# LSTM over a 256-step sequence with a residual add to its input

A Trainium2 kernel in raw Bass, and a series of changes to it. Each change is traced through the code, then its result is given.

The kernel runs 256 LSTM steps as 32 blocks of eight steps and adds the hidden state to `x`. The tensor engine transposes a block of `x` into `xT_ps`, projects it into `proj_ps`, and for each step opens the gate banks with `inject` (`start=True`) and adds the product with `hT` in `recur`. The scalar engine copies `xT_ps` to `xT` and takes every Tanh (sigmoids are tanh of half the argument), while the vector engine forms the products, the cell state, the hidden rows, their transposes and the residual sum. The sync engine loads `x_rows` and `xy` and stores the results; the gpsimd engine builds `ident` and `pick`. `gates_ps` alternates between two sets of three PSUM banks, and engines are ordered by named semaphores whose counts rise with the step or block number.

## The reference

~~~python
import numpy as np
import jax
import jax.numpy as jnp
def _softmax(x, axis=-1):
    return jax.nn.softmax(x, axis=axis)
def _gelu(x):
    return jax.nn.gelu(x, approximate=True)
def _silu(x):
    return jax.nn.silu(x)
def _sigmoid(x):
    return jax.nn.sigmoid(x)
def _layernorm(x, axis=-1, eps=1e-05):
    m = jnp.mean(x, axis=axis, keepdims=True)
    v = jnp.var(x, axis=axis, keepdims=True)
    return (x - m) / jnp.sqrt(v + eps)
def _scatter_add(tgt, idx, src, axis=0):
    return tgt.at[idx].add(src)
def _segment_sum(src, seg, n):
    return jax.ops.segment_sum(src, seg, n)
kernel_name = 'mk_cond_resid_d1_seqx_r4_b29770'
def setup_inputs(seed: int=0):
    np.random.seed(seed)
    _w = jnp.asarray
    def _rec_inputs():
        import jax
        import jax.numpy as jnp
        _rk = jax.random.key(seed)
        x = -0.000125 + 0.9999 * jax.random.normal(jax.random.fold_in(_rk, 1), (8, 256, 256), jnp.float32)
        _lenS = 256 - jax.random.randint(jax.random.fold_in(_rk, 7), (8,), 0, max(1, 256 // 4) + 1, jnp.int32)
        _lenS2 = 256 - jax.random.randint(jax.random.fold_in(_rk, 8), (8,), 0, max(1, 256 // 4) + 1, jnp.int32)
        cond_1024 = -0.00493535 + 1.00056 * jax.random.normal(jax.random.fold_in(_rk, 11), (8, 256), jnp.float32)
        return (x, cond_1024)
    x, cond_1024 = _rec_inputs()
    def _L0_cond_setup():
        import jax, jax.numpy as jnp
        import numpy as np
        def _lstm(x, h0, Wx, Wh, b):
            H = h0.shape[1]
            xW = jnp.einsum('ntd,dk->ntk', x, Wx) + b
            c0 = jnp.zeros_like(h0)
            def step(carry, xw_t):
                prev_h, prev_c = carry
                a = xw_t + prev_h @ Wh
                i = jax.nn.sigmoid(a[:, :H])
                f = jax.nn.sigmoid(a[:, H:2 * H])
                o = jax.nn.sigmoid(a[:, 2 * H:3 * H])
                g = jnp.tanh(a[:, 3 * H:])
                next_c = f * prev_c + i * g
                next_h = o * jnp.tanh(next_c)
                return ((next_h, next_c), next_h)
            _, hs = jax.lax.scan(step, (h0, c0), jnp.swapaxes(xW, 0, 1))
            return jnp.swapaxes(hs, 0, 1)
        key = jax.random.key(seed)
        k_x, k_h0, k_wx, k_wh = jax.random.split(key, 4)
        N, T, D, H = (64, 128, 256, 256)
        x = jax.random.normal(k_x, (N, T, D), dtype=jnp.float32)
        h0 = jax.random.normal(k_h0, (N, H), dtype=jnp.float32)
        Wx = jax.random.normal(k_wx, (D, 4 * H), dtype=jnp.float32) / jnp.sqrt(jnp.float32(D))
        Wh = jax.random.normal(k_wh, (H, 4 * H), dtype=jnp.float32) / jnp.sqrt(jnp.float32(H))
        b = jnp.zeros((4 * H,), dtype=jnp.float32)
        return {'x': x, 'h0': h0, 'Wx': Wx, 'Wh': Wh, 'b': b}
    _L0_cond_all = _L0_cond_setup()
    _L0_cond_in = {k: v for k, v in _L0_cond_all.items() if k in ('Wx', 'Wh', 'b')}
    del _L0_cond_all
    return {'x': x, 'cond_1024': cond_1024, 'L0_cond_Wx': _L0_cond_in['Wx'], 'L0_cond_Wh': _L0_cond_in['Wh'], 'L0_cond_b': _L0_cond_in['b']}
def reference(x, cond_1024, L0_cond_Wx, L0_cond_Wh, L0_cond_b):
    import jax
    import jax.numpy as jnp
    def _L0_cond_ref(x, h0, Wx, Wh, b):
        import jax, jax.numpy as jnp
        import numpy as np
        def _lstm(x, h0, Wx, Wh, b):
            H = h0.shape[1]
            xW = jnp.einsum('ntd,dk->ntk', x, Wx) + b
            c0 = jnp.zeros_like(h0)
            def step(carry, xw_t):
                prev_h, prev_c = carry
                a = xw_t + prev_h @ Wh
                i = jax.nn.sigmoid(a[:, :H])
                f = jax.nn.sigmoid(a[:, H:2 * H])
                o = jax.nn.sigmoid(a[:, 2 * H:3 * H])
                g = jnp.tanh(a[:, 3 * H:])
                next_c = f * prev_c + i * g
                next_h = o * jnp.tanh(next_c)
                return ((next_h, next_c), next_h)
            _, hs = jax.lax.scan(step, (h0, c0), jnp.swapaxes(xW, 0, 1))
            return jnp.swapaxes(hs, 0, 1)
        return _lstm(x, h0, Wx, Wh, b)
    x = x + _L0_cond_ref(x, cond_1024, L0_cond_Wx, L0_cond_Wh, L0_cond_b)
    return x
_drawn_inputs = setup_inputs
def setup_inputs(seed=0):
    import zlib
    import numpy as np
    out = dict(_drawn_inputs(seed))
    spreads = {'L0_cond_b': (0.0, 0.1)}
    factors = {'cond_1024': 4.727}
    for name, (base, spread) in spreads.items():
        noise = np.random.default_rng([zlib.crc32(name.encode()), seed]).standard_normal(out[name].shape)
        drawn = base * np.exp(spread * noise) if base else spread * noise
        out[name] = jnp.asarray(drawn.astype(out[name].dtype))
    for name, factor in factors.items():
        out[name] = (out[name] * factor).astype(out[name].dtype)
    return out
~~~

## The kernel

This version passes the check below.

~~~python
from contextlib import ExitStack
import concourse.bass as bass
from concourse import mybir
F32 = mybir.dt.float32
ALU = mybir.AluOpType
ACT = mybir.ActivationFunctionType
def lstm_residual_kernel(nc, x, cond, Wx, Wh, b, out):
    N, T, D = x.shape
    HID = cond.shape[1]
    P = 128
    NG = 4
    U = 32
    NQ = P // U
    NC = HID // P
    COLS = NG * NC * U
    IFG = 3 * U
    PARTS = [slice(0, IFG), slice(IFG, 2 * IFG), slice(2 * IFG, COLS)]
    GATE_AT = [0, U, 2 * IFG, 2 * U]
    GATE_STEP = [IFG, IFG, U, IFG]
    BLOCK = 8
    NBLK = T // BLOCK
    ROWS = N * BLOCK
    assert D == HID and NC == 2 and NC * ROWS == P and T % BLOCK == 0
    x_blocks = x.rearrange("n (k t) d -> k n t d", t=BLOCK)
    x_quads = x.rearrange("n (k t) (g j) -> k g n t j", t=BLOCK, g=NQ)
    out_quads = out.rearrange("n (k t) (g j) -> k g n t j", t=BLOCK, g=NQ)
    with ExitStack() as ctx:
        def sb(name, shape, dt=F32):
            return ctx.enter_context(nc.sbuf_tensor(name, shape, dt))
        def pb(name):
            return ctx.enter_context(nc.psum_tensor(name, [P, 512], F32))
        def sem(name):
            return ctx.enter_context(nc.semaphore(name))
        wx_in = sb("wx_in", [P, NC, NG * HID])
        wh_in = sb("wh_in", [P, NC, NG * HID])
        wx = sb("wx", [P, NC, NQ, COLS])
        wh = sb("wh", [P, NC, NQ, COLS])
        b_all = sb("b_all", [P, NG * HID])
        bias = sb("bias", [P, 2, COLS])
        ident = sb("ident", [P, P])
        pick = sb("pick", [P, BLOCK, 2, N])
        x_rows = sb("x_rows", [ROWS, D])
        xT = sb("xT", [P, NC, ROWS])
        xproj = sb("xproj", [P, 2, COLS])
        h_rows = sb("h_rows", [P, BLOCK, NC, U])
        h0_rows = sb("h0_rows", [P, NC, U])
        hT = sb("hT", [P, NC, U])
        xy = sb("xy", [P, BLOCK, NC, U])
        gates = sb("gates", [P, 2, NC, 4 * U])
        tanh_o = sb("tanh_o", [P, NC, U])
        products = sb("products", [P, NC, 2 * U])
        tanh_c = sb("tanh_c", [P, NC, U])
        gates_ps = [[pb(f"gates_ps{k}{part}") for part in range(len(PARTS))] for k in range(2)]
        proj_ps = pb("proj_ps")
        xT_ps = pb("xT_ps")
        def c_ps(s, c):
            return gates_ps[s % 2][c][:, IFG:IFG + U]
        wx_loaded = sem("wx_loaded")
        wh_loaded = sem("wh_loaded")
        b_loaded = sem("b_loaded")
        h0_loaded = sem("h0_loaded")
        x_loaded = sem("x_loaded")
        xy_loaded = sem("xy_loaded")
        y_stored = sem("y_stored")
        zeros_set = sem("zeros_set")
        ps_zeroed = sem("ps_zeroed")
        ident_set = sem("ident_set")
        pick_set = sem("pick_set")
        wx_scaled = sem("wx_scaled")
        wh_scaled = sem("wh_scaled")
        bias_set = sem("bias_set")
        h0_scaled = sem("h0_scaled")
        x_turned = sem("x_turned")
        xT_ready = sem("xT_ready")
        proj_done = sem("proj_done")
        proj_ready = sem("proj_ready")
        injected = sem("injected")
        ifg_done = [sem(f"ifg_done{c}") for c in range(NC)]
        o_done = sem("o_done")
        tanh_done = [sem(f"tanh_done{c}") for c in range(NC)]
        products_done = [sem(f"products_done{c}") for c in range(NC)]
        c_kept = sem("c_kept")
        c_ready = [sem(f"c_ready{c}") for c in range(NC)]
        tanh_c_done = [sem(f"tanh_c_done{c}") for c in range(NC)]
        h_rows_done = [sem(f"h_rows_done{c}") for c in range(NC)]
        hT_ready = [sem(f"hT_ready{c}") for c in range(NC)]
        y_ready = sem("y_ready")
        block = ctx.enter_context(nc.Block())
        @block.sync
        def _(sp):
            def load_x(k):
                sp.dma_start(x_rows[:, :], x_blocks[k]).then_inc(x_loaded, 16)
            def load_xy(k):
                for g in range(NQ):
                    sp.dma_start(xy[U * g:U * g + N, :, :, :].rearrange("p t c u -> p t (c u)"),
                                 x_quads[k, g]).then_inc(xy_loaded, 16)
            def store_y(k):
                sp.wait_ge(y_ready, 2 * k + 2)
                for g in range(NQ):
                    sp.dma_start(out_quads[k, g],
                                 xy[U * g:U * g + N, :, :, :].rearrange("p t c u -> p t (c u)")).then_inc(y_stored, 16)
            load_x(0)
            sp.dma_start(wx_in[:, :, :], Wx.rearrange("(c p) k -> p c k", p=P)).then_inc(wx_loaded, 16)
            sp.dma_start(b_all[:, :], b.partition_broadcast(P)).then_inc(b_loaded, 16)
            sp.wait_ge(zeros_set, 3)
            for g in range(NQ):
                sp.dma_start(h0_rows[U * g:U * g + N, :, :].rearrange("p c u -> p (c u)"),
                             cond[:, 2 * U * g:2 * U * (g + 1)]).then_inc(h0_loaded, 16)
            load_xy(0)
            for k in (1, 2):
                sp.wait_ge(x_turned, k)
                load_x(k)
            def swap_xy(k):
                store_y(k)
                sp.wait_ge(y_stored, 16 * NQ * (k + 1))
                load_xy(k + 1)
            with sp.Fori(0, NBLK - 3) as k:
                swap_xy(k)
                sp.wait_ge(x_turned, k + 3)
                load_x(k + 3)
            with sp.Fori(NBLK - 3, NBLK - 1) as k:
                swap_xy(k)
            store_y(NBLK - 1)
            sp.wait_ge(y_stored, 16 * NQ * NBLK)
        @block.gpsimd
        def _(pool):
            nc.gpsimd.memset(ident[:, :], 0.0).then_inc(ident_set, 1)
            pool.wait_ge(ident_set, 1)
            nc.gpsimd.affine_select(out=ident[:, :], in_=ident[:, :], compare_op=ALU.not_equal, fill=1.0,
                                    base=0, pattern=[[-1, P]], channel_multiplier=1).then_inc(ident_set, 1)
            pool.wait_ge(ident_set, 2)
            for hi in range(2):
                nc.gpsimd.tensor_copy(pick[:, :, hi, :],
                                      ident[:, ROWS * hi:ROWS * (hi + 1)].rearrange("p (n t) -> p t n", n=N)
                                      ).then_inc(pick_set, 1)
        def gate_columns(w, q):
            a, d = GATE_AT[q], GATE_STEP[q]
            if d == U:
                return w[..., a:a + 2 * U].rearrange("... (c u) -> ... c u", c=NC)
            return w[..., 0:NC * d].rearrange("... (c d) -> ... c d", c=NC)[..., a:a + U]
        def scaled(w_out, w_in, c, q):
            return (gate_columns(w_out[:, c, :, :], q),
                    w_in[:, c, HID * q:HID * (q + 1)].rearrange("p (g c u) -> p g c u", g=NQ, c=NC))
        WX_SCALE = [0.5, 0.5, 0.5, 1.0]
        WH_SCALE = [0.25, 0.25, 0.25, 0.5]
        @block.scalar
        def _(act):
            for g in range(NQ):
                act.dma_start(wh_in[U * g:U * (g + 1), :, :],
                              Wh[2 * U * g:2 * U * (g + 1), :].rearrange("(c u) k -> u c k", c=NC)).then_inc(wh_loaded, 16)
            def copy_xT(k):
                act.wait_ge(x_turned, k + 1)
                nc.scalar.copy(xT[:, :, :], xT_ps[:, 0:NC * ROWS].rearrange("p (c r) -> p c r", c=NC)
                               ).then_inc(xT_ready, 1)
            copy_xT(0)
            act.wait_ge(wx_loaded, 16)
            for q in range(NG):
                nc.scalar.mul(*scaled(wx, wx_in, 1, q), WX_SCALE[q]).then_inc(wx_scaled, 1)
            act.wait_ge(wh_loaded, 16 * NQ)
            for q in range(NG):
                nc.scalar.mul(*scaled(wh, wh_in, 1, q), WH_SCALE[q]).then_inc(wh_scaled, 1)
            def step(k, s):
                t = BLOCK * k + s
                for c in range(NC):
                    act.wait_ge(ifg_done[c], t + 1)
                    nc.scalar.activation(gates[:, s % 2, c, 0:IFG], gates_ps[s % 2][c][:, 0:IFG],
                                         ACT.Tanh).then_inc(tanh_done[c], 1)
                act.wait_ge(o_done, t + 1)
                nc.scalar.activation(tanh_o[:, :, :], gates_ps[s % 2][2][:, 0:NC * U].rearrange("p (c u) -> p c u", c=NC),
                                     ACT.Tanh)
                for c in range(NC):
                    act.wait_ge(c_ready[c], t + 1)
                    nc.scalar.activation(tanh_c[:, c, :], c_ps(s, c), ACT.Tanh, scale=0.5).then_inc(tanh_c_done[c], 1)
            copy_xT(1)
            with act.Fori(0, NBLK - 2) as k:
                for s in range(BLOCK):
                    if s == BLOCK - 1:
                        copy_xT(k + 2)
                    step(k, s)
            with act.Fori(NBLK - 2, NBLK) as k:
                for s in range(BLOCK):
                    step(k, s)
        @block.vector
        def _(dve):
            def copy_proj(k, gg):
                nc.vector.tensor_tensor(xproj[:, gg, :], proj_ps[:, COLS * gg:COLS * (gg + 1)], bias[:, gg, :],
                                        ALU.add).then_inc(proj_ready, 1)
            def add_x(k, part):
                steps_of = slice(BLOCK // 2 * part, BLOCK // 2 * (part + 1))
                xv = xy[:, steps_of, :, :].rearrange("p t c u -> p (t c u)")
                nc.vector.scalar_tensor_tensor(out=xv, in0=h_rows[:, steps_of, :, :].rearrange("p t c u -> p (t c u)"),
                                               scalar=0.5, in1=xv, op0=ALU.mult, op1=ALU.add).then_inc(y_ready, 1)
            def add_up(c, to):
                return nc.vector.scalar_tensor_tensor(out=to, in0=products[:, c, U:2 * U], scalar=0.5,
                                                      in1=products[:, c, 0:U], op0=ALU.mult, op1=ALU.add)
            def step(k, s):
                t = BLOCK * k + s
                def multiply(c):
                    G = gates[:, s % 2, c, :]
                    dve.wait_ge(tanh_done[c], t + 1)
                    nc.vector.scalar_tensor_tensor(out=products[:, c, :], in0=G[:, 0:2 * U], scalar=1.0,
                                                   in1=G[:, 2 * U:4 * U], op0=ALU.add, op1=ALU.mult
                                                   ).then_inc(products_done[c], 1)
                def new_c(c):
                    dve.wait_ge(products_done[c], t + 1)
                    add_up(c, c_ps(s, c)).then_inc(c_ready[c], 1)
                def keep_c(c):
                    add_up(c, gates[:, (s + 1) % 2, c, 3 * U:4 * U]).then_inc(c_kept, 1)
                def hidden(c):
                    dve.wait_ge(tanh_c_done[c], t + 1)
                    nc.vector.scalar_tensor_tensor(out=h_rows[:, s, c, :], in0=tanh_o[:, c, :], scalar=1.0,
                                                   in1=tanh_c[:, c, :], op0=ALU.add, op1=ALU.mult
                                                   ).then_inc(h_rows_done[c], 1)
                def turn(c):
                    dve.wait_ge(h_rows_done[c], t + 1)
                    nc.vector.transpose(hT[:, c, :], h_rows[:, s, c, :]).then_inc(hT_ready[c], 1)
                multiply(0)
                new_c(0)
                multiply(1)
                keep_c(0)
                new_c(1)
                hidden(0)
                keep_c(1)
                turn(0)
                hidden(1)
                turn(1)
            def steps(k, last=False):
                for s in range(BLOCK):
                    step(k, s)
                    if s == BLOCK // 2:
                        dve.wait_ge(xy_loaded, 16 * NQ * (k + 1))
                        add_x(k, 0)
                    if s == BLOCK - 2 and not last:
                        dve.wait_ge(proj_done, k + 2)
                        dve.wait_ge(injected, BLOCK * (k + 1))
                        copy_proj(k + 1, 0)
                        copy_proj(k + 1, 1)
                    if s == BLOCK - 1:
                        dve.wait_ge(h_rows_done[1], BLOCK * (k + 1))
                        add_x(k, 1)
            nc.vector.memset(h0_rows[:, :, :], 0.0).then_inc(zeros_set, 1)
            nc.vector.memset(xy[:, :, :, :], 0.0).then_inc(zeros_set, 1)
            nc.vector.memset(gates[:, 0, :, 3 * U:4 * U], 0.0).then_inc(zeros_set, 1)
            for k in range(2):
                for bank in gates_ps[k]:
                    nc.vector.memset(bank[:, 0:IFG], 0.0).then_inc(ps_zeroed, 1)
            dve.wait_ge(b_loaded, 16)
            for hi in range(2):
                part = slice(ROWS * hi, ROWS * (hi + 1))
                for q in range(NG):
                    at = HID * q + 4 * U * hi
                    nc.vector.tensor_scalar(gate_columns(bias[part, :, :], q),
                                            b_all[part, at:at + 4 * U].rearrange("p (g c u) -> p g c u", g=2, c=NC),
                                            WX_SCALE[q], None, ALU.mult).then_inc(bias_set, 1)
            dve.wait_ge(h0_loaded, 16 * NQ)
            nc.vector.tensor_scalar(h0_rows[:, :, :], h0_rows[:, :, :], 2.0, None, ALU.mult).then_inc(h0_scaled, 1)
            dve.wait_ge(h0_scaled, 1)
            for c in range(NC):
                nc.vector.transpose(hT[:, c, :], h0_rows[:, c, :]).then_inc(hT_ready[c], 1)
            dve.wait_ge(wx_loaded, 16)
            for q in range(NG):
                nc.vector.tensor_scalar(*scaled(wx, wx_in, 0, q), WX_SCALE[q], None, ALU.mult).then_inc(wx_scaled, 1)
            dve.wait_ge(wh_loaded, 16 * NQ)
            for q in range(NG):
                nc.vector.tensor_scalar(*scaled(wh, wh_in, 0, q), WH_SCALE[q], None, ALU.mult).then_inc(wh_scaled, 1)
            dve.wait_ge(bias_set, 2 * NG)
            dve.wait_ge(proj_done, 1)
            copy_proj(0, 0)
            copy_proj(0, 1)
            dve.wait_ge(zeros_set, 3)
            with dve.Fori(0, NBLK - 1) as k:
                steps(k)
            steps(NBLK - 1, last=True)
        @block.tensor
        def _(pe):
            def turn_x():
                for c in range(NC):
                    last = nc.tensor.transpose(xT_ps[:, c * ROWS:(c + 1) * ROWS], x_rows[:, c * P:(c + 1) * P],
                                               ident[0:ROWS, 0:ROWS])
                last.then_inc(x_turned, 1)
            PIECES = [(gg, at, c) for gg in range(2) for at in (0, COLS // 2) for c in range(NC)]
            assert len(PIECES) == BLOCK
            def project(piece):
                gg, at, c = PIECES[piece]
                for hi in range(2):
                    last = nc.tensor.matmul(proj_ps[ROWS * hi:ROWS * (hi + 1), COLS * gg + at:COLS * gg + at + COLS // 2],
                                            xT[:, c, :], wx[:, c, 2 * hi + gg, at:at + COLS // 2],
                                            start=(piece == 0), stop=(c == NC - 1), skip_group_check=True)
                if piece == BLOCK - 1:
                    last.then_inc(proj_done, 1)
            def bank(s, g, part, a, z):
                return gates_ps[s % 2][part][U * g:U * g + N, a:z]
            def inject(s):
                for part, cols in enumerate(PARTS):
                    for g in range(NQ):
                        last = nc.tensor.matmul(bank(s, g, part, 0, cols.stop - cols.start), pick[:, s, g // 2, :], xproj[:, g % 2, cols],
                                                start=True, stop=False, skip_group_check=True)
                last.then_inc(injected, 1)
            def recur(s, c, part, a=0, z=None):
                at = PARTS[part].start
                z = z or PARTS[part].stop - at
                for g in range(NQ):
                    last = nc.tensor.matmul(bank(s, g, part, a, z), hT[:, c, 0:N], wh[:, c, g, at + a:at + z],
                                            start=False, stop=(c == NC - 1), skip_group_check=True)
                return last
            def steps(k, ahead):
                for s in range(BLOCK):
                    t = BLOCK * k + s
                    pe.wait_ge(hT_ready[0], t + 1)
                    recur(s, 0, 0)
                    recur(s, 0, 1, 0, IFG // 2)
                    pe.wait_ge(hT_ready[1], t + 1)
                    recur(s, 1, 0).then_inc(ifg_done[0], 1)
                    recur(s, 0, 1, IFG // 2, IFG)
                    recur(s, 1, 1).then_inc(ifg_done[1], 1)
                    recur(s, 0, 2)
                    recur(s, 1, 2).then_inc(o_done, 1)
                    if s < BLOCK - 1:
                        if s == BLOCK - 2 and ahead == 2:
                            pe.wait_ge(x_loaded, 16 * (k + 3))
                        inject(s + 1)
                        if ahead:
                            project(s + 1)
                        if s == BLOCK - 2 and ahead == 2:
                            turn_x()
                    elif ahead:
                        pe.wait_ge(proj_ready, 2 * (k + 2))
                        if ahead == 2:
                            pe.wait_ge(xT_ready, k + 3)
                        inject(0)
                        if ahead == 2:
                            project(0)
            pe.wait_ge(ident_set, 2)
            pe.wait_ge(x_loaded, 16)
            turn_x()
            pe.wait_ge(xT_ready, 1)
            pe.wait_ge(wx_scaled, NC * NG)
            for piece in range(BLOCK):
                project(piece)
            pe.wait_ge(x_loaded, 32)
            turn_x()
            pe.wait_ge(pick_set, 2)
            pe.wait_ge(ps_zeroed, 2 * len(PARTS))
            pe.wait_ge(proj_ready, 2)
            inject(0)
            pe.wait_ge(xT_ready, 2)
            project(0)
            pe.wait_ge(wh_scaled, NC * NG)
            with pe.Fori(0, NBLK - 2) as k:
                steps(k, 2)
            steps(NBLK - 2, 1)
            steps(NBLK - 1, 0)
_INS = ['x', 'cond_1024', 'L0_cond_Wx', 'L0_cond_Wh', 'L0_cond_b']
_OUTS = [((8, 256, 256), 'float32')]
def kernel(**inputs):
    import numpy as _np
    import concourse.bacc as _bacc
    from concourse import mybir as _mybir
    from concourse.bass_utils import run_bass_kernel_spmd as _run
    nc = _bacc.Bacc("TRN2", target_bir_lowering=False, num_devices=1)
    arrays, args = {}, []
    for name in _INS:
        a = _np.ascontiguousarray(inputs[name])
        arrays[f"in_{name}_dram"] = a
        args.append(nc.dram_tensor(f"in_{name}_dram", a.shape, _mybir.dt.from_np(a.dtype), kind="ExternalInput").ap())
    for i, (shape, dtype) in enumerate(_OUTS):
        dt = _mybir.dt.from_np(_np.dtype(dtype))
        args.append(nc.dram_tensor(f"out_{i}_dram", shape, dt, kind="ExternalOutput").ap())
    lstm_residual_kernel(nc, *args)
    r = _run(nc, [arrays], core_ids=[0])
    got = tuple(r.results[0][f"out_{i}_dram"] for i in range(len(_OUTS)))
    return got[0]
~~~

## The check

Each version is built for the chip and then run in the instruction-level simulator with its race detector on. The run must end, and the outputs must be finite and agree with the reference within bounds. A version can fail by a data race (a PSUM bank conflict among them), a semaphore race, a deadlock, NaN or inf, wrong values, a read of memory that it has not written, or a refusal by the build. The simulator fills memory that was never written with NaN and refuses most reads of bytes that still belong to an earlier tile.

## Change 1, to the kernel above

~~~diff
--- before.py
+++ after.py
@@ -182,6 +182,10 @@
                     step(k, s)
         @block.vector
         def _(dve):
+            def copy_xT(k):
+                dve.wait_ge(x_turned, k + 1)
+                nc.vector.tensor_copy(xT[:, :, :], xT_ps[:, 0:NC * ROWS].rearrange("p (c r) -> p c r", c=NC)
+                                      ).then_inc(xT_ready, 1)
             def copy_proj(k, gg):
                 nc.vector.tensor_tensor(xproj[:, gg, :], proj_ps[:, COLS * gg:COLS * (gg + 1)], bias[:, gg, :],
                                         ALU.add).then_inc(proj_ready, 1)
@@ -190,43 +194,31 @@
                 xv = xy[:, steps_of, :, :].rearrange("p t c u -> p (t c u)")
                 nc.vector.scalar_tensor_tensor(out=xv, in0=h_rows[:, steps_of, :, :].rearrange("p t c u -> p (t c u)"),
                                                scalar=0.5, in1=xv, op0=ALU.mult, op1=ALU.add).then_inc(y_ready, 1)
-            def add_up(c, to):
-                return nc.vector.scalar_tensor_tensor(out=to, in0=products[:, c, U:2 * U], scalar=0.5,
-                                                      in1=products[:, c, 0:U], op0=ALU.mult, op1=ALU.add)
-            def step(k, s):
+            def state(k, s, c):
                 t = BLOCK * k + s
-                def multiply(c):
-                    G = gates[:, s % 2, c, :]
-                    dve.wait_ge(tanh_done[c], t + 1)
-                    nc.vector.scalar_tensor_tensor(out=products[:, c, :], in0=G[:, 0:2 * U], scalar=1.0,
-                                                   in1=G[:, 2 * U:4 * U], op0=ALU.add, op1=ALU.mult
-                                                   ).then_inc(products_done[c], 1)
-                def new_c(c):
-                    dve.wait_ge(products_done[c], t + 1)
-                    add_up(c, c_ps(s, c)).then_inc(c_ready[c], 1)
-                def keep_c(c):
-                    add_up(c, gates[:, (s + 1) % 2, c, 3 * U:4 * U]).then_inc(c_kept, 1)
-                def hidden(c):
-                    dve.wait_ge(tanh_c_done[c], t + 1)
-                    nc.vector.scalar_tensor_tensor(out=h_rows[:, s, c, :], in0=tanh_o[:, c, :], scalar=1.0,
-                                                   in1=tanh_c[:, c, :], op0=ALU.add, op1=ALU.mult
-                                                   ).then_inc(h_rows_done[c], 1)
-                def turn(c):
-                    dve.wait_ge(h_rows_done[c], t + 1)
-                    nc.vector.transpose(hT[:, c, :], h_rows[:, s, c, :]).then_inc(hT_ready[c], 1)
-                multiply(0)
-                new_c(0)
-                multiply(1)
-                keep_c(0)
-                new_c(1)
-                hidden(0)
-                keep_c(1)
-                turn(0)
-                hidden(1)
-                turn(1)
+                G = gates[:, s % 2, c, :]
+                dve.wait_ge(tanh_done[c], t + 1)
+                nc.vector.scalar_tensor_tensor(out=products[:, c, :], in0=G[:, 0:2 * U], scalar=1.0,
+                                               in1=G[:, 2 * U:4 * U], op0=ALU.add, op1=ALU.mult).then_inc(products_done[c], 1)
+                dve.wait_ge(products_done[c], t + 1)
+                nc.vector.scalar_tensor_tensor(out=gates[:, (s + 1) % 2, c, 3 * U:4 * U], in0=products[:, c, U:2 * U],
+                                               scalar=0.5, in1=products[:, c, 0:U], op0=ALU.mult,
+                                               op1=ALU.add).then_inc(c_ready[c], 1)
+            def hidden(k, s, c):
+                t = BLOCK * k + s
+                dve.wait_ge(tanh_c_done[c], t + 1)
+                nc.vector.scalar_tensor_tensor(out=h_rows[:, s, c, :], in0=tanh_o[:, c, :], scalar=1.0,
+                                               in1=tanh_c[:, c, :], op0=ALU.add, op1=ALU.mult).then_inc(h_rows_done[c], 1)
+                dve.wait_ge(h_rows_done[c], t + 1)
+                nc.vector.transpose(hT[:, c, :], h_rows[:, s, c, :]).then_inc(hT_ready[c], 1)
             def steps(k, last=False):
                 for s in range(BLOCK):
-                    step(k, s)
+                    for c in range(NC):
+                        state(k, s, c)
+                    for c in range(NC):
+                        hidden(k, s, c)
+                    if s == 0 and not last:
+                        copy_xT(k + 1)
                     if s == BLOCK // 2:
                         dve.wait_ge(xy_loaded, 16 * NQ * (k + 1))
                         add_x(k, 0)
~~~

The vector engine now writes the cell state once, into `gates`, raising `c_ready` there, and gains its own `copy_xT`, called after step 0 of each block but the last. Two things are to be checked: whether the `c_ps(s, c)` that the scalar engine's Tanh reads holds the step's new state, and whether each turned block is copied into `xT` and counted in `xT_ready` exactly once.

`c_ps(s, c)` is `gates_ps[s % 2][c][:, IFG:IFG + U]`, columns 96 to 127, and the removed `new_c` was its writer. The writers left for `gates_ps[0][0]` are `nc.vector.memset(bank[:, 0:IFG], 0.0)`, `inject` and `recur`. Part 0 is 96 columns wide, so all three stay in columns 0 to 95. `state` puts the new state into `gates` and raises `c_ready[0]` to 1. In step 0 the scalar engine's wait passes, and its Tanh reads columns 96 to 127 of a bank where they were never written. On a chip it would take leftover bytes as the state.

The scalar engine keeps `copy_xT(0)`, `copy_xT(1)` and 30 trips of `copy_xT(k + 2)`, 32 copies in all. The vector engine adds copies 1 to 31, so `xT_ready` is offered 63 increments for 32 turned blocks. This is a second fault, met later: the vector engine's first copy follows `hidden(k, s, c)`, which waits for `tanh_c_done[c]`, raised by that same Tanh. The unwritten read comes first.

Verdict: it reads memory that it has not written, or goes out of bounds.

Result: the version read memory that it had not written, or went out of bounds.

~~~text
RuntimeError: Attempt to read data for psum tensor gates_ps00 (id: 1) accessed memory that's uninitialized
~~~

## Change 2, to the kernel above

~~~diff
--- before.py
+++ after.py
@@ -35,7 +35,7 @@
         wh_in = sb("wh_in", [P, NC, NG * HID])
         wx = sb("wx", [P, NC, NQ, COLS])
         wh = sb("wh", [P, NC, NQ, COLS])
-        b_all = sb("b_all", [P, NG * HID])
+        b_all = sb("b_all", [P, NG, 4 * U])
         bias = sb("bias", [P, 2, COLS])
         ident = sb("ident", [P, P])
         pick = sb("pick", [P, BLOCK, 2, N])
@@ -55,7 +55,7 @@
         xT_ps = pb("xT_ps")
         def c_ps(s, c):
             return gates_ps[s % 2][c][:, IFG:IFG + U]
-        wx_loaded = sem("wx_loaded")
+        wx_loaded = [sem(f"wx_loaded{c}") for c in range(NC)]
         wh_loaded = sem("wh_loaded")
         b_loaded = sem("b_loaded")
         h0_loaded = sem("h0_loaded")
@@ -100,8 +100,12 @@
                     sp.dma_start(out_quads[k, g],
                                  xy[U * g:U * g + N, :, :, :].rearrange("p t c u -> p t (c u)")).then_inc(y_stored, 16)
             load_x(0)
-            sp.dma_start(wx_in[:, :, :], Wx.rearrange("(c p) k -> p c k", p=P)).then_inc(wx_loaded, 16)
-            sp.dma_start(b_all[:, :], b.partition_broadcast(P)).then_inc(b_loaded, 16)
+            for g in range(NQ):
+                sp.dma_start(wh_in[U * g:U * (g + 1), :, :],
+                             Wh[2 * U * g:2 * U * (g + 1), :].rearrange("(c u) k -> u c k", c=NC)).then_inc(wh_loaded, 16)
+            for hi in range(2):
+                sp.dma_start(b_all[ROWS * hi:ROWS * (hi + 1), :, :],
+                             b.rearrange("(q h j) -> h q j", q=NG, h=2)[hi].partition_broadcast(ROWS)).then_inc(b_loaded, 16)
             sp.wait_ge(zeros_set, 3)
             for g in range(NQ):
                 sp.dma_start(h0_rows[U * g:U * g + N, :, :].rearrange("p c u -> p (c u)"),
@@ -141,24 +145,24 @@
         def scaled(w_out, w_in, c, q):
             return (gate_columns(w_out[:, c, :, :], q),
                     w_in[:, c, HID * q:HID * (q + 1)].rearrange("p (g c u) -> p g c u", g=NQ, c=NC))
+        WX_BY_ACT = [(1, 0), (1, 1)]
+        WH_BY_ACT = [(1, 0), (1, 1), (1, 2)]
         WX_SCALE = [0.5, 0.5, 0.5, 1.0]
         WH_SCALE = [0.25, 0.25, 0.25, 0.5]
         @block.scalar
         def _(act):
-            for g in range(NQ):
-                act.dma_start(wh_in[U * g:U * (g + 1), :, :],
-                              Wh[2 * U * g:2 * U * (g + 1), :].rearrange("(c u) k -> u c k", c=NC)).then_inc(wh_loaded, 16)
+            for c in range(NC):
+                act.dma_start(wx_in[:, c, :], Wx[P * c:P * (c + 1), :]).then_inc(wx_loaded[c], 16)
             def copy_xT(k):
                 act.wait_ge(x_turned, k + 1)
                 nc.scalar.copy(xT[:, :, :], xT_ps[:, 0:NC * ROWS].rearrange("p (c r) -> p c r", c=NC)
                                ).then_inc(xT_ready, 1)
-            copy_xT(0)
-            act.wait_ge(wx_loaded, 16)
-            for q in range(NG):
-                nc.scalar.mul(*scaled(wx, wx_in, 1, q), WX_SCALE[q]).then_inc(wx_scaled, 1)
+            act.wait_ge(wx_loaded[1], 16)
+            for c, q in WX_BY_ACT:
+                nc.scalar.mul(*scaled(wx, wx_in, c, q), WX_SCALE[q]).then_inc(wx_scaled, 1)
             act.wait_ge(wh_loaded, 16 * NQ)
-            for q in range(NG):
-                nc.scalar.mul(*scaled(wh, wh_in, 1, q), WH_SCALE[q]).then_inc(wh_scaled, 1)
+            for c, q in WH_BY_ACT:
+                nc.scalar.mul(*scaled(wh, wh_in, c, q), WH_SCALE[q]).then_inc(wh_scaled, 1)
             def step(k, s):
                 t = BLOCK * k + s
                 for c in range(NC):
@@ -244,25 +248,31 @@
             for k in range(2):
                 for bank in gates_ps[k]:
                     nc.vector.memset(bank[:, 0:IFG], 0.0).then_inc(ps_zeroed, 1)
-            dve.wait_ge(b_loaded, 16)
+            dve.wait_ge(x_turned, 1)
+            nc.vector.tensor_copy(xT[:, :, :], xT_ps[:, 0:NC * ROWS].rearrange("p (c r) -> p c r", c=NC)
+                                  ).then_inc(xT_ready, 1)
+            def scale_rest(w_out, w_in, c, factors, others, done):
+                for q in range(NG):
+                    if (c, q) not in others:
+                        nc.vector.tensor_scalar(*scaled(w_out, w_in, c, q), factors[q], None, ALU.mult).then_inc(done, 1)
+            for c in range(NC):
+                dve.wait_ge(wx_loaded[c], 16)
+                scale_rest(wx, wx_in, c, WX_SCALE, WX_BY_ACT, wx_scaled)
+            dve.wait_ge(b_loaded, 32)
             for hi in range(2):
                 part = slice(ROWS * hi, ROWS * (hi + 1))
                 for q in range(NG):
-                    at = HID * q + 4 * U * hi
                     nc.vector.tensor_scalar(gate_columns(bias[part, :, :], q),
-                                            b_all[part, at:at + 4 * U].rearrange("p (g c u) -> p g c u", g=2, c=NC),
+                                            b_all[part, q, :].rearrange("p (g c u) -> p g c u", g=2, c=NC),
                                             WX_SCALE[q], None, ALU.mult).then_inc(bias_set, 1)
             dve.wait_ge(h0_loaded, 16 * NQ)
             nc.vector.tensor_scalar(h0_rows[:, :, :], h0_rows[:, :, :], 2.0, None, ALU.mult).then_inc(h0_scaled, 1)
             dve.wait_ge(h0_scaled, 1)
             for c in range(NC):
                 nc.vector.transpose(hT[:, c, :], h0_rows[:, c, :]).then_inc(hT_ready[c], 1)
-            dve.wait_ge(wx_loaded, 16)
-            for q in range(NG):
-                nc.vector.tensor_scalar(*scaled(wx, wx_in, 0, q), WX_SCALE[q], None, ALU.mult).then_inc(wx_scaled, 1)
             dve.wait_ge(wh_loaded, 16 * NQ)
-            for q in range(NG):
-                nc.vector.tensor_scalar(*scaled(wh, wh_in, 0, q), WH_SCALE[q], None, ALU.mult).then_inc(wh_scaled, 1)
+            for c in range(NC):
+                scale_rest(wh, wh_in, c, WH_SCALE, WH_BY_ACT, wh_scaled)
             dve.wait_ge(bias_set, 2 * NG)
             dve.wait_ge(proj_done, 1)
             copy_proj(0, 0)
@@ -330,9 +340,14 @@
                         inject(0)
                         if ahead == 2:
                             project(0)
+            def warm_up(count):
+                for _ in range(count):
+                    nc.tensor.matmul(proj_ps[0:U, 0:P], ident[:, 0:U], ident[:, :], start=True, stop=True)
             pe.wait_ge(ident_set, 2)
+            warm_up(7)
             pe.wait_ge(x_loaded, 16)
             turn_x()
+            warm_up(12)
             pe.wait_ge(xT_ready, 1)
             pe.wait_ge(wx_scaled, NC * NG)
             for piece in range(BLOCK):
~~~

The weight and bias loads are rearranged, scaling is redivided between the scalar and vector engines, the vector engine makes the first `xT` copy, and `warm_up` matmuls write into `proj_ps`. Two things are to be checked: whether `project` accumulates nothing that `warm_up` left in `proj_ps`, and whether each slice of `wx` and `wh` is scaled once, after its load, before `wx_scaled` and `wh_scaled` release its readers.

`warm_up` leaves values and set bits in partitions 0 to 31, columns 0 to 127 of `proj_ps`, which is one bank. `project(0)` follows it in the tensor engine's stream, and its two matmuls, with `start=(piece == 0)`, cover partitions 0 to 63 and 64 to 127. The Trainium skill's page "PSUM — Partial Sum Buffer" states that such a matmul clears the written bits of the whole bank in every quadrant it touches and overwrites its own output. Pieces 2, 4 and 6 then meet clear bits and overwrite; pieces 1, 3, 5 and 7 add the second half. Nothing of `warm_up` survives in the sum.

For `wx` the scalar engine takes (1, 0) and (1, 1) after `wx_loaded[1]`; `scale_rest` takes the other six after `wx_loaded[c]`. That makes 8, the count in `pe.wait_ge(wx_scaled, NC * NG)`. For `wh` it is 3 and 5, again 8, both behind `wh_loaded` at 64, the sum of four loads of 16. `gate_columns` gives each gate its own columns, so each slice is scaled once.

Verdict: it passes the check.

Result: the version passed the check.

## Change 3, on top of change 2

~~~diff
--- before.py
+++ after.py
@@ -85,6 +85,9 @@
         h_rows_done = [sem(f"h_rows_done{c}") for c in range(NC)]
         hT_ready = [sem(f"hT_ready{c}") for c in range(NC)]
         y_ready = sem("y_ready")
+        def load_wh(engine, g):
+            engine.dma_start(wh_in[U * g:U * (g + 1), :, :],
+                             Wh[2 * U * g:2 * U * (g + 1), :].rearrange("(c u) k -> u c k", c=NC)).then_inc(wh_loaded, 16)
         block = ctx.enter_context(nc.Block())
         @block.sync
         def _(sp):
@@ -100,12 +103,11 @@
                     sp.dma_start(out_quads[k, g],
                                  xy[U * g:U * g + N, :, :, :].rearrange("p t c u -> p t (c u)")).then_inc(y_stored, 16)
             load_x(0)
-            for g in range(NQ):
-                sp.dma_start(wh_in[U * g:U * (g + 1), :, :],
-                             Wh[2 * U * g:2 * U * (g + 1), :].rearrange("(c u) k -> u c k", c=NC)).then_inc(wh_loaded, 16)
             for hi in range(2):
                 sp.dma_start(b_all[ROWS * hi:ROWS * (hi + 1), :, :],
                              b.rearrange("(q h j) -> h q j", q=NG, h=2)[hi].partition_broadcast(ROWS)).then_inc(b_loaded, 16)
+            for g in range(NQ // 2):
+                load_wh(sp, g)
             sp.wait_ge(zeros_set, 3)
             for g in range(NQ):
                 sp.dma_start(h0_rows[U * g:U * g + N, :, :].rearrange("p c u -> p (c u)"),
@@ -153,6 +155,8 @@
         def _(act):
             for c in range(NC):
                 act.dma_start(wx_in[:, c, :], Wx[P * c:P * (c + 1), :]).then_inc(wx_loaded[c], 16)
+            for g in range(NQ // 2, NQ):
+                load_wh(act, g)
             def copy_xT(k):
                 act.wait_ge(x_turned, k + 1)
                 nc.scalar.copy(xT[:, :, :], xT_ps[:, 0:NC * ROWS].rearrange("p (c r) -> p c r", c=NC)
@@ -265,6 +269,10 @@
                     nc.vector.tensor_scalar(gate_columns(bias[part, :, :], q),
                                             b_all[part, q, :].rearrange("p (g c u) -> p g c u", g=2, c=NC),
                                             WX_SCALE[q], None, ALU.mult).then_inc(bias_set, 1)
+            dve.wait_ge(bias_set, 2 * NG)
+            dve.wait_ge(proj_done, 1)
+            copy_proj(0, 0)
+            copy_proj(0, 1)
             dve.wait_ge(h0_loaded, 16 * NQ)
             nc.vector.tensor_scalar(h0_rows[:, :, :], h0_rows[:, :, :], 2.0, None, ALU.mult).then_inc(h0_scaled, 1)
             dve.wait_ge(h0_scaled, 1)
@@ -273,10 +281,6 @@
             dve.wait_ge(wh_loaded, 16 * NQ)
             for c in range(NC):
                 scale_rest(wh, wh_in, c, WH_SCALE, WH_BY_ACT, wh_scaled)
-            dve.wait_ge(bias_set, 2 * NG)
-            dve.wait_ge(proj_done, 1)
-            copy_proj(0, 0)
-            copy_proj(0, 1)
             dve.wait_ge(zeros_set, 3)
             with dve.Fori(0, NBLK - 1) as k:
                 steps(k)
@@ -342,8 +346,9 @@
                             project(0)
             def warm_up(count):
                 for _ in range(count):
-                    nc.tensor.matmul(proj_ps[0:U, 0:P], ident[:, 0:U], ident[:, :], start=True, stop=True)
+                    nc.tensor.matmul(gates_ps[1][2][0:U, P:2 * P], ident[:, 0:U], ident[:, :], start=True, stop=True)
             pe.wait_ge(ident_set, 2)
+            pe.wait_ge(ps_zeroed, 2 * len(PARTS))
             warm_up(7)
             pe.wait_ge(x_loaded, 16)
             turn_x()
@@ -352,6 +357,7 @@
             pe.wait_ge(wx_scaled, NC * NG)
             for piece in range(BLOCK):
                 project(piece)
+            warm_up(4)
             pe.wait_ge(x_loaded, 32)
             turn_x()
             pe.wait_ge(pick_set, 2)
~~~

The `Wh` loads are split between two queues, the first `copy_proj` pair moves ahead of the `h0_rows` work, and `warm_up` writes into `gates_ps[1][2]`, with four more matmuls after `project`. Two things are to be checked: whether `warm_up` disturbs no value or accumulation that the gates use in that bank, and whether `proj_done` can arrive without anything the vector engine issues after its earlier wait.

`warm_up` writes partitions 0 to 31, columns 128 to 255 of `gates_ps[1][2]`. The gates use columns 0 to 63 of that bank, because `PARTS[2]` spans 192 to 256, and the memset covers columns 0 to 95. `pe.wait_ge(ps_zeroed, 2 * len(PARTS))` before `warm_up(7)` asks for 6, one per memset, so no memset shares the bank with a matmul. The Trainium skill's page "PSUM — Partial Sum Buffer" states that a starting matmul clears bits, not data, so the zeros stay. All 23 warm-up matmuls precede `inject(1)`, which opens that bank's sum with its own `start=True`.

On the way to `proj_done` the tensor engine needs `ident_set` 2, `ps_zeroed` 6, `x_loaded` 16, `xT_ready` 1 and `wx_scaled` 8. The vector engine's six memsets of `gates_ps`, its `tensor_copy` and its six `wx` scalings all stand above `dve.wait_ge(proj_done, 1)`. The scalar engine's two `wx` scalings wait for `wx_loaded[1]`, loaded from its own queue. The `h0_rows` and `wh` work behind the wait feeds `hT_ready` and `wh_scaled`, awaited after `project`.

Verdict: it passes the check.

Result: the version passed the check.

## Change 4, on top of change 2

~~~diff
--- before.py
+++ after.py
@@ -111,19 +111,17 @@
                 sp.dma_start(h0_rows[U * g:U * g + N, :, :].rearrange("p c u -> p (c u)"),
                              cond[:, 2 * U * g:2 * U * (g + 1)]).then_inc(h0_loaded, 16)
             load_xy(0)
-            for k in (1, 2):
-                sp.wait_ge(x_turned, k)
-                load_x(k)
+            sp.wait_ge(x_turned, 1)
+            load_x(1)
             def swap_xy(k):
                 store_y(k)
                 sp.wait_ge(y_stored, 16 * NQ * (k + 1))
                 load_xy(k + 1)
-            with sp.Fori(0, NBLK - 3) as k:
+            with sp.Fori(0, NBLK - 2) as k:
+                sp.wait_ge(x_turned, k + 2)
+                load_x(k + 2)
                 swap_xy(k)
-                sp.wait_ge(x_turned, k + 3)
-                load_x(k + 3)
-            with sp.Fori(NBLK - 3, NBLK - 1) as k:
-                swap_xy(k)
+            swap_xy(NBLK - 2)
             store_y(NBLK - 1)
             sp.wait_ge(y_stored, 16 * NQ * NBLK)
         @block.gpsimd
~~~

The sync engine now loads block `k + 2` of `x` before `swap_xy(k)` in one loop, instead of block `k + 3` after it, and runs the last swap outside. Two things are to be checked: whether each `x_turned` wait guarantees that `x_rows` has been read before `load_x` overwrites it, and whether every `x_loaded` count the tensor engine awaits comes from a load not itself waiting on that engine's later work.

`turn_x` puts `x_turned` on the second of its two transposes. A transpose is a matmul, and the Trainium skill's page "TensorE: Matmul & The Clock Gate" states that matmuls complete in program order, so the count covers both reads of `x_rows`. `x_turned` at `k + 2` means that blocks 0 to `k + 1` are turned, and `load_x(k + 2)` overwrites a buffer whose last content, block `k + 1`, has been read. `load_x(1)` likewise waits for count 1.

The loads are blocks 0, 1 and 2 to 31, 32 in all; the largest wait, `16 * (k + 3)` at `k` = 29, is 512, which is 32 times 16. In block `k` the tensor engine waits at step 6 for `load_x(k + 2)`, issued at the head of trip `k`. Ahead of it stands `swap_xy(k - 1)`, which needs `y_ready` at `2 * k`: the two `add_x` calls of each block through `k - 1`. Those use steps up to step 7 of block `k - 1`, and the load's own `x_turned` count of `k + 2` comes from `turn_x` in step 6 of that block, work finished without the awaited load. For `k` = 0 the load needs the second `turn_x` of the preamble, fed by `load_x(1)`. No wait leads back to itself.

Verdict: it passes the check.

Result: the version passed the check.

## Change 5, on top of change 3

~~~diff
--- before.py
+++ after.py
@@ -246,12 +246,12 @@
                     if s == BLOCK - 1:
                         dve.wait_ge(h_rows_done[1], BLOCK * (k + 1))
                         add_x(k, 1)
+            for k in range(2):
+                for bank in gates_ps[k]:
+                    nc.vector.memset(bank[:, 0:IFG], 0.0).then_inc(ps_zeroed, 1)
             nc.vector.memset(h0_rows[:, :, :], 0.0).then_inc(zeros_set, 1)
             nc.vector.memset(xy[:, :, :, :], 0.0).then_inc(zeros_set, 1)
             nc.vector.memset(gates[:, 0, :, 3 * U:4 * U], 0.0).then_inc(zeros_set, 1)
-            for k in range(2):
-                for bank in gates_ps[k]:
-                    nc.vector.memset(bank[:, 0:IFG], 0.0).then_inc(ps_zeroed, 1)
             dve.wait_ge(x_turned, 1)
             nc.vector.tensor_copy(xT[:, :, :], xT_ps[:, 0:NC * ROWS].rearrange("p (c r) -> p c r", c=NC)
                                   ).then_inc(xT_ready, 1)
@@ -361,7 +361,6 @@
             pe.wait_ge(x_loaded, 32)
             turn_x()
             pe.wait_ge(pick_set, 2)
-            pe.wait_ge(ps_zeroed, 2 * len(PARTS))
             pe.wait_ge(proj_ready, 2)
             inject(0)
             pe.wait_ge(xT_ready, 2)
~~~

The memsets of the `gates_ps` banks move ahead of those of `h0_rows`, `xy` and `gates`, and the tensor engine's second `ps_zeroed` wait, before `inject(0)`, is removed. Two things are to be checked: whether a remaining `ps_zeroed` wait precedes every tensor-engine write into `gates_ps`, and whether `zeros_set` still reaches 3 only after the three memsets that its waiters rely on.

The tensor engine's stream opens with `pe.wait_ge(ident_set, 2)` and `pe.wait_ge(ps_zeroed, 2 * len(PARTS))`. Its writes into `gates_ps` follow in that same stream: `warm_up(7)`, `warm_up(12)`, `warm_up(4)`, `inject(0)`, then every `recur` and later `inject`. The six memsets each carry `.then_inc(ps_zeroed, 1)`, so a count of 6 means that all six have completed. The removed line asked for the same 6 on a semaphore that only counts up, so it held back nothing that the first wait had let through.

`zeros_set` is raised by one on each of the memsets of `h0_rows`, `xy` and the `gates` slice, so 3 still takes all three, whatever precedes them. The sync engine's wait for 3 stands before the `h0_rows` loads and `load_xy(0)`, which write over two of those buffers. The vector engine's wait for 3 stands before step 0, whose `multiply` reads the zero state in `gates`. The moved memsets wait for nothing, and all nine stand above `dve.wait_ge(x_turned, 1)`, so both counts arrive.

Verdict: it passes the check.

Result: the version passed the check.
